# A change to a kernel

A Trainium2 kernel in raw Bass. Each change is traced through the code before it is run; then its result is given, and at the end why.

## The inputs

From the reference program:

~~~python
kernel_name = 'mk_early_fusion_d1_tok_img768_r4_188ae3'
~~~

The reference program's inputs, by name, type and shape:

~~~text
x: float32 [8, 3, 112, 112]
txt: float32 [8, 128, 192]
L0_tok_W: float32 [768, 192]
L0_tok_b: float32 [192]
L0_tok_positions: float32 [1, 192, 14, 14]
L0_tok_cls_embedding: float32 [1, 1, 192]
L0_attn_e: float32 [2, 512, 192]
L0_attn_p: float32 [2, 512, 192]
L0_attn_ln_w: float32 [192]
L0_attn_W_qk: float32 [12, 192]
L0_attn_W_o: float32 [192, 2304]
L0_attn_wte: float32 [50257, 192]
L0_ffn_gate_w: float32 [192, 16]
L0_ffn_gate_b: float32 [16]
L0_ffn_bias: float32 [16]
L0_ffn_Wu: float32 [16, 192, 128]
L0_ffn_bu: float32 [16, 128]
L0_ffn_Wg: float32 [16, 192, 128]
L0_ffn_bg: float32 [16, 128]
L0_ffn_Wd: float32 [16, 128, 192]
L0_ffn_bd: float32 [16, 192]
L0_ffn_sWu: float32 [192, 128]
L0_ffn_sbu: float32 [128]
L0_ffn_sWg: float32 [192, 128]
L0_ffn_sbg: float32 [128]
L0_ffn_sWd: float32 [128, 192]
L0_ffn_sbd: float32 [192]
~~~

## The kernel

This version passes the check below. Parts that the changes do not touch are left out, as marked.

~~~python
from contextlib import ExitStack
import concourse.bass as bass
from concourse import mybir
F32 = mybir.dt.float32
F32R = mybir.dt.float32r
BF16 = mybir.dt.bfloat16
ALU = mybir.AluOpType
ACT = mybir.ActivationFunctionType
AX = mybir.AxisListType
P = 128
EPS = 1e-5
MASKED = -1e30
NEVER = -3e38
class Tally:
    def __init__(self, sem):
        self.sem, self.base, self.n = sem, 0, 0
    @property
    def at(self):
        return self.base + self.n
    def mark(self, ins):
        ins.then_inc(self.sem, 1)
        self.n += 1
    def restart(self, base):
        self.base, self.n = base, 0
def early_fusion_kernel(nc, x, txt, tok_W, tok_b, tok_pos, tok_cls, ln_w, W_qk, W_o, wte,
                        gate_w, gate_b, bias, Wu, bu, Wg, bg, Wd, bd, sWu, sbu, sWg, sbg, sWd, sbd, out):
    B, C, HI, WI = x.shape
    NTXT, E = txt.shape[1:]
    PS = 16
    G = HI // PS
    NIMG = 1 + G * G
    S = NIMG + NTXT
    TAIL = S - P
    NH = W_qk.shape[0]
    EB = E - P
    V = wte.shape[0]
    NE = Wu.shape[0]
    HID = Wu.shape[2]
    PAIRS = B // 2
    GRP = 4
    UPB = NH // GRP
    UPP = 2 * UPB
    SP = P + 64
    CW = 2 * S
    TT = 2 * TAIL
# ... lines 46 to 58 stand in the diff
    ROUTE = 2.5
    NW = NE + 1
    with ExitStack() as ctx:
        def sb(name, shape, dt=F32):
            return ctx.enter_context(nc.sbuf_tensor(name, shape, dt))
        def sem(name):
            return ctx.enter_context(nc.semaphore(name))
        bank = [ctx.enter_context(nc.psum_tensor(f"bank{n}", [P, 512], F32)) for n in range(8)]
        ident = sb("ident", [P, P])
        identb = sb("identb", [P, P], BF16)
        cmask = sb("cmask", [P, P], BF16)
        tmask = sb("tmask", [P, 64], BF16)
        mhalf = sb("mhalf", [P, 4])
# ... lines 72 to 88 stand in the diff
                n *= d
# ... lines 90 to 98 stand in the diff
        lnw = sb("lnw", [P, E])
        gwa = sb("gwa", [P, NE])
        gwb = sb("gwb", [64, NE])
# ... lines 102 to 109 stand in the diff
        z = sb("z", [P, 2, 2, E])
        st = sb("st", [P, 4, 6])
# ... lines 112 to 116 left out
        xa = sb("xa", [P, 2, SP])
        xb = sb("xb", [P, 2, SP])
        qa = part_of(area_a, 0, P, 2, 3, NH, 64)
        qb = part_of(area_b, 0, P, 2, 3, NH, 64)
# ... lines 121 to 123 left out
        pm = sb("pm", [P, 2, GRP, P])
        pt = sb("pt", [P, 2, 2, S])
# ... lines 126 to 132 stand in the diff
        fa = part_of(area_a, 0, P, PAIRS, CW)
        fb = part_of(area_a, PAIRS * CW, P, PAIRS, CW)
        xf = hin[:].rearrange("p b c e -> p (b c e)").rearrange("p (i t e) -> p i t e", i=PAIRS, t=3)
# ... lines 136 to 144 left out
        PAD = 8
# ... lines 146 to 151 stand in the diff
        wrb = sb("wrb", [P, 2, 2, HID])
        wdn = sb("wdn", [P, 2, E])
# ... lines 154 to 160 stand in the diff
        xbh = sb("xbh", [P, PAIRS, CW], F32R)
        xbl = sb("xbl", [P, PAIRS, CW], F32R)
        wah = sb("wah", [P, 2, 2, HID], F32R)
        wal = sb("wal", [P, 2, 2, HID], F32R)
# ... lines 165 to 186 stand in the diff
        s_w2 = sem("s_w2")
# ... lines 188 to 193 left out
        xnT_ready = sem("xnT_ready")
        qa_ready = sem("qa_ready")
        qb_ready = sem("qb_ready")
# ... lines 197 to 209 left out
        ot_act = sem("ot_act")
# ... lines 211 to 217 stand in the diff
        avg_psum = sem("avg_psum")
        avg_ready = sem("avg_ready")
        c_psum = sem("c_psum")
# ... lines 221 to 233 left out
        bias_added = sem("bias_added")
# ... lines 235 to 245 left out
        out_done = sem("out_done")
        dve_own = sem("dve_own")
        pool_own = sem("pool_own")
# ... lines 249 to 273 stand in the diff
            sp.dma_start(gwa[:], gate_w[0:P, :]).then_inc(s_small2, 16)
            sp.dma_start(gwb[:], gate_w[P:E, :]).then_inc(s_small2, 16)
            sp.dma_start(gbb[:], gate_b.rearrange("(a e) -> a e", a=1).broadcast_to([P, NE])).then_inc(s_small2, 16)
# ... lines 277 to 285 stand in the diff
                    sp.dma_start(wrb[0:64, slot, c, :], w[P:E, :]).then_inc(w_in[slot], 16)
                    sp.dma_start(wrb[64:P, slot, c, :], w[P:E, :]).then_inc(w_in[slot], 16)
            def load_down(slot, dn, b1, b2):
                sp.dma_start(wdn[:, slot, :], dn).then_inc(wd_in[slot], 16)
                sp.dma_start(bcol[:, slot, 0:1], b1).then_inc(wd_in[slot], 16)
                sp.dma_start(bcol[:, slot, 1:2], b2).then_inc(wd_in[slot], 16)
# ... lines 292 to 297 left out
            def split_done(k):
                sp.wait_ge(wal_ready, k + 1)
                sp.wait_ge(wbs_ready, k + 1)
# ... lines 301 to 306 left out
            with sp.Fori(0, (NE - 2) // 2) as j:
                sp.wait_ge(down_done, 16 * j + 8)
# ... lines 309 to 311 left out
                sp.wait_ge(down_done, 16 * j + 16)
# ... lines 313 to 315 left out
            sp.wait_ge(down_done, 8 * (NE - 1))
# ... lines 317 to 326 stand in the diff
            wte_v = wte[0:P * WROWS, :].rearrange("(p c r) e -> c p r e", p=P, r=WR)
            own.mark(pool.memset(ident[:], 0.0))
            own.mark(pool.memset(cmask[:], 0.0))
            own.mark(pool.memset(tmask[:], 0.0))
# ... lines 331 to 333 left out
            pool.wait_ge(pool_own, own.at)
            own.mark(pool.affine_select(out=ident[:], in_=ident[:], compare_op=ALU.not_equal, fill=1.0,
                                        base=0, pattern=[[-1, P]], channel_multiplier=1))
            own.mark(pool.affine_select(out=cmask[:], in_=cmask[:], compare_op=ALU.is_ge, fill=MASKED,
                                        base=0, pattern=[[-1, P]], channel_multiplier=1))
# ... lines 339 to 344 stand in the diff
            own.mark(pool.affine_select(out=upper[:], in_=upper[:], compare_op=ALU.is_gt, fill=1.0,
                                        base=64, pattern=[[0, 1]], channel_multiplier=-1))
            own.mark(pool.affine_select(out=sign[:], in_=sign[:], compare_op=ALU.is_gt, fill=-1.0,
                                        base=64, pattern=[[0, 1]], channel_multiplier=-1))
            own.mark(pool.memset(mhalf[:], -0.5))
# ... lines 350 to 407 stand in the diff
                pool.wait_ge(xfT_dve, 2 * i + 2)
                pool.tensor_tensor(xbl[:, i], fb[:, i], xbh[:, i].bitcast(F32), ALU.subtract).then_inc(x_low, 1)
            for i in range(PAIRS - 1):
                rstd(3, PAIRS + i + 1)
# ... lines 412 to 422 left out
            with pool.Fori(0, NE // 2 - 1) as j:
                w_low(0, 2 * j + 2)
                w_low(1, 2 * j + 3)
# ... lines 426 to 454 stand in the diff
                act.activation(xb[0:64, b, :], bank[7][0:64, SP:2 * SP], ACT.Copy).then_inc(xnT_ready, 1)
# ... lines 456 to 467 left out
            def prob_out(u, U):
                act.wait_ge(turned_main, U + 1)
                at = 0 if u < UPB else TAIL
                act.activation(pT0[:, :, at:at + P], bank[2][:, :].rearrange("p (j t) -> p j t", j=GRP),
                               ACT.Copy).then_inc(probT_main, 1)
            def mix_out(u, U):
                g, b = u % UPB, u // UPB
# ... lines 475 to 496 stand in the diff
                    exps(u + 1, U + u + 1)
                    if u >= 1:
                        mix_out(u - 1, U + u - 1)
# ... lines 500 to 505 stand in the diff
                prob_out(5, U + 5)
# ... lines 507 to 512 stand in the diff
            act.wait_ge(avg_psum, 1)
            def features_act(i):
                act.wait_ge(xfT_psum, i + 1)
                act.activation(fa[:, i, :], bank[i % 2][:, 0:CW], ACT.Copy).then_inc(xfT_act, 1)
                act.activation(xah[:, i, :], bank[i % 2][:, 0:CW], ACT.Copy).then_inc(xfT_act, 1)
# ... lines 518 to 527 left out
            act.activation(wah[:, 0], wra[:, 0], ACT.Copy).then_inc(wh_ready, 1)
            act.activation(wbt[:], wrb[:, 0], ACT.Copy, scale=sign[:, 0:1]).then_inc(wh_ready, 1)
# ... lines 530 to 535 left out
            def w_high(slot, loads):
                act.wait_ge(w_in[slot], 16 * WLOADS * loads)
                act.activation(wah[:, slot], wra[:, slot], ACT.Copy).then_inc(wh_ready, 1)
                act.activation(wbt[:], wrb[:, slot], ACT.Copy, scale=sign[:, 0:1]).then_inc(wh_ready, 1)
# ... lines 540 to 557 left out
            for q in range(NT // 4):
# ... lines 559 to 608 stand in the diff
                    pe.wait_ge(xnT_ready, 2 * bt)
                pe.transpose(bank[7][:, 0:P], z[:, b, 0, 0:P], ident[:])
                pe.transpose(bank[7][:, P:SP], z[0:64, b, 1, 0:P], ident[0:64, 0:64])
                pe.transpose(bank[7][0:64, SP:SP + P], z[:, b, 0, P:E], ident[:])
                pe.transpose(bank[7][0:64, SP + P:2 * SP], z[0:64, b, 1, P:E], ident[0:64, 0:64]).then_inc(xnT_psum, 1)
            def scores(u, U):
                g, b = u % UPB, u // UPB
                h = GRP * g
                main = bank[0][:, :].rearrange("p (j t) -> p j t", j=GRP)
# ... lines 618 to 696 left out
            def project(U, between=()):
                pe.wait_ge(ot_act, U + UPP)
                pe.wait_ge(ot_dve, 2 * (U + UPB))
# ... lines 700 to 710 left out
            turn_in(1, 1, 0)
# ... lines 712 to 732 stand in the diff
                for u in range(UPP - 1):
                    queries_in(2 * i + (u + 1) // UPB, (u + 1) % UPB)
                    scores(u + 1, U + u + 1)
                    if u >= 1:
# ... lines 737 to 748 stand in the diff
                if not last:
# ... lines 750 to 752 left out
                if last:
                    pe.wait_ge(s_small2, 96)
# ... lines 755 to 761 stand in the diff
            def products(dst, c, i, k):
                o = dst[:, 0:CW]
# ... lines 764 to 838 left out
        def _(dve):
            own = Tally(dve_own)
# ... lines 841 to 879 stand in the diff
            dve.scalar_tensor_tensor(out=w2a[:], in0=w2a[:], scalar=SCALE, in1=w2a[:], op0=ALU.mult,
                                     op1=ALU.mult).then_inc(s_w2, 1)
# ... lines 882 to 891 stand in the diff
                    own.mark(dve.bn_stats(st[0:src.shape[0], t, :], src))
                dve.wait_ge(dve_own, own.at)
# ... lines 894 to 896 left out
                dve.wait_ge(dve_own, own.at)
                dve.tensor_scalar(ve[:, 0:n], mv[:, 0:n, 1], add, None, ALU.add).then_inc(var_ready, 1)
            def norm_begin(h):
                stats_begin([h[:, 0, 0, :], h[:, 0, 1, :], h[:, 1, 0, :], h[:, 1, 1, :]], EPS * EPS / (1.0 + EPS))
            def norm_end(i, h):
                dve.wait_ge(rstd_ready, i + 1)
                for b in range(2):
# ... lines 904 to 906 left out
                    dve.wait_ge(dve_own, own.at)
                    dve.tensor_tensor(z[:, b], z[:, b], lnw[:].rearrange("p (a e) -> p a e", a=1)
                                      .broadcast_to([P, 2, E]), ALU.mult).then_inc(z_ready, 1)
# ... lines 910 to 912 left out
            def queries(b, bt, groups=range(UPB)):
                dve.wait_ge(xnT_ready, 2 * bt + 2)
                for h in range(GRP * groups[0], GRP * (groups[-1] + 1)):
                    last = dve.tensor_scalar(qa[:, b, :, h, :], xa[:, b, :].rearrange("p (c t) -> p c t", c=3),
                                             w2a[:, h:h + 1], None, ALU.mult)
                    if h % GRP == GRP - 1:
                        last.then_inc(qa_ready, 1)
# ... lines 920 to 938 left out
            def tails_out(u, U):
                at = P if u < UPB else 0
# ... lines 941 to 953 left out
            def residual(i):
                for t in range(3):
                    dve.wait_ge(wo_done, 2 * i + (1 if t < 2 else 2))
                    n, m = COLS[t][1], t // 2
                    src = bank[4][:, t * E:(t + 1) * E] if t < 2 else bank[5][0:n, 0:E]
# ... lines 959 to 988 left out
            def w_stack(slot, k):
                dve.wait_ge(wh_ready, 2 * k + 2)
                dve.scalar_tensor_tensor(out=wbs[:, slot], in0=wrb[:, slot], scalar=upper[:, 0:1],
                                         in1=wbt[:].bitcast(F32), op0=ALU.mult, op1=ALU.add).then_inc(wbs_ready, 1)
            def fuse(n, st_):
# ... lines 994 to 998 left out
                dve.scalar_tensor_tensor(out=hidT[:, sl, 0:CW], in0=bank[2 + sl][:, 0:CW],
                                         scalar=bcol[:, (n // PAIRS) % 2, 1:2], in1=sil[:, sl, :], op0=ALU.add,
                                         op1=ALU.mult).then_inc(hid_ready, 1)
            def features_out(i):
# ... lines 1003 to 1017 stand in the diff
                    divide(u, U + u)
                    maxima(u + 1, U + u + 1)
                    if u >= 1:
# ... lines 1021 to 1037 stand in the diff
                        if u == 3:
                            keep(0, i + 1)
                            queries(0, 2 * i + 2, [0])
                        if u == 4:
                            queries(0, 2 * i + 2, [1, 2])
                divide(5, U + 5)
# ... lines 1044 to 1049 stand in the diff
                mix_out(5, U + 5)
                if not last:
# ... lines 1052 to 1084 left out
            def rows(v, n):
# ... lines 1086 to 1098 left out
            def first_four(v, n):
# ... lines 1100 to 1108 left out
                side, step = 0, 1
                while step < n:
                    link(dve.tensor_tensor(scan[:, 1 - side, :, PAD:PAD + n], scan[:, side, :, PAD:PAD + n],
                                           scan[:, side, :, PAD - step:PAD - step + n], ALU.add))
                    side, step = 1 - side, 2 * step
# ... lines 1114 to 1132 left out
            def gather(n, st_, e):
                sl, i = n % 2, n % PAIRS
                for t in range(3):
# ... lines 1136 to 1138 left out
                    src = bank[4 + sl][:, t * E:(t + 1) * E] if t < 2 else bank[6 + sl][0:TT, 0:E]
# ... lines 1140 to 1206 left out
~~~

## The check

Each version is built for the chip and then run in the instruction-level simulator with its race detector on. The run must end, and the outputs must be finite and agree with the reference within bounds. A version can fail by a data race, a semaphore race, a deadlock, NaN or inf, wrong values, a read of memory that it has not written, or a refusal by the build. The simulator fills memory that was never written with NaN and refuses most reads of bytes that still belong to an earlier tile.

## Change 1, to the kernel above

~~~diff
--- before.py
+++ after.py
@@ -46,13 +46,15 @@
     COLS = [(0, P), (CW - P, P), (P, TT)]
     NCH = NH * E // P
     SCALE = float(E) ** -0.5
-    KC = C * PS * PS // P
-    BG = B * G
+    IMG = HI * WI // PS
+    HALF = PS // 2
+    PATCH = C * PS
     WROWS = V // P
-    WR = 49
+    WR = 14
+    NCHUNK = WROWS // WR
     WREST = V - P * WROWS
-    assert TAIL <= 64 and EB == 64 and HID == P and WROWS == WR * B and NH == GRP * UPB
-    assert PAIRS == 4
+    assert TAIL <= 64 and EB == 64 and HID == P and WROWS == WR * NCHUNK and NH == GRP * UPB
+    assert PAIRS == 4 and PATCH == 48 and G * G <= 64
     NT = 3 * PAIRS
     TG = NE // 2
     TOPK = 4
@@ -72,17 +74,18 @@
         vmean = sb("vmean", [P, 1])
         nregi = sb("nregi", [P, 2], mybir.dt.int32)
         nregf = sb("nregf", [P, 2])
-        firsthalf = sb("firsthalf", [P, 1])
+        shift = sb("shift", [P, 2])
         nreg = sb("nreg", [P, 2])
         nnreg = sb("nnreg", [P, 2])
         upper = sb("upper", [P, 1])
         sign = sb("sign", [P, 1])
-        wtok = sb("wtok", [P, KC, E])
+        wtok = sb("wtok", [2 * PATCH, HALF, E])
         tokb = sb("tokb", [P, 2])
         posr = sb("posr", [P, 2, 4 * G * G])
-        posx = sb("posx", [P, 2, G, B, G])
+        posx = sb("posx", [P, 2, P])
+        postab = sb("postab", [P, E])
         area_a = sb("area_a", [P, 2 * NH * SP])
-        area_b = sb("area_b", [P, C * PS * WI])
+        area_b = sb("area_b", [P, 2 * NH * SP])
         def part_of(area, at, *shape):
             n = 1
             for d in shape[1:]:
@@ -90,9 +93,8 @@
             names = "abcd"[:len(shape) - 1]
             dims = {c: d for c, d in zip(names, shape[1:])}
             return area[0:shape[0], at:at + n].rearrange(f"p ({' '.join(names)}) -> p {' '.join(names)}", **dims)
-        wo_raw = part_of(area_a, 0, P, 2, NCH, P)
-        xpat = part_of(area_b, 0, BG, C, G, PS * PS)
         woT = sb("woT", [P, NCH, E])
+        wo_low = sb("wo_low", [64, NCH, P])
         wqk = sb("wqk", [NH, E])
         w2a = sb("w2a", [P, NH])
         w2b = sb("w2b", [64, NH])
@@ -102,8 +104,6 @@
         gbb = sb("gbb", [P, NE])
         rbias = sb("rbias", [P, NE])
         bdx = sb("bdx", [NW, E])
-        patT = sb("patT", [P, 2, KC, BG])
-        emb = sb("emb", [BG, G, E])
         hin = sb("hin", [P, B, 2, E])
         htail = sb("htail", [P, PAIRS, E])
         R = sb("R", [P, NT, E])
@@ -126,7 +126,10 @@
         pT0 = sb("pT0", [P, GRP, S])
         pT1 = sb("pT1", [P, GRP, TAIL])
         oT = sb("oT", [P, NCH, CW])
-        ximg = oT[0:BG].rearrange("p c t -> p (c t)")[:, 0:C * PS * WI].rearrange("p (c w) -> p c w", c=C)
+        xflat = oT[0:2 * PATCH].rearrange("p c t -> p (c t)")[:, 0:B * IMG]
+        ximg = xflat.rearrange("p (b s) -> p b s", b=B)
+        wo_raw = [R[:].rearrange("p t e -> p (t e)").rearrange("p (c k) -> p c k", c=NCH), wo_low]
+        wbar = sb("wbar", [P, 3, E])
         wrest = sb("wrest", [P, E])
         avg = sb("avg", [P, 2])
         cbc = sb("cbc", [P, E])
@@ -146,6 +149,7 @@
         scan = sb("scan", [P, 2, NT, PAD + NE])
         wts = sb("wts", [P, NT, NW])
         wT = part_of(area_b, 0, NW, NT, P)
+        emb_bank = [bank[n] for n in (6, 5, 3, 2)]
         wT_bank = [bank[n] for n in (0, 2, 1)]
         bias_bank = [bank[n] for n in (3, 0, 2, 1, 4, 6)]
         wra = sb("wra", [P, 2, 2, HID])
@@ -154,7 +158,7 @@
         bcol = sb("bcol", [P, 2, 2])
         sil = part_of(area_b, NT * P, P, 2, CW)
         hidT = sb("hidT", [P, 2, CW])
-        with nc.sbuf_tensor("wacc", [P, WR, E], F32) as wacc:
+        with nc.sbuf_tensor("wacc", [P, 2, WR, E], F32) as wacc:
             pass
         xah = sb("xah", [P, PAIRS, CW], F32R)
         xal = sb("xal", [P, PAIRS, CW], F32R)
@@ -165,22 +169,19 @@
         wbs = sb("wbs", [P, 2, 2, HID], F32R)
         wbt = sb("wbt", [P, 2, HID], F32R)
         s_const = sem("s_const")
-        s_x = sem("s_x")
+        s_x = [sem(f"s_x{i}") for i in range(PAIRS)]
+        s_shift = sem("s_shift")
         s_tokw = sem("s_tokw")
-        s_xpat = sem("s_xpat")
         s_pos = sem("s_pos")
         s_wo = sem("s_wo")
         s_small = sem("s_small")
         s_small2 = sem("s_small2")
-        s_text = sem("s_text")
-        s_emb = [sem("s_emb_first"), sem("s_emb_rest")]
+        s_text = [sem("s_text_first"), sem("s_text_rest")]
         s_zero = sem("s_zero")
         s_posx = sem("s_posx")
         s_posps = sem("s_posps")
-        s_patps = sem("s_patps")
-        s_patT = sem("s_patT")
         s_embps = sem("s_embps")
-        s_embsb = sem("s_embsb")
+        s_hin = sem("s_hin")
         s_wops = sem("s_wops")
         s_woT = sem("s_woT")
         s_wqps = sem("s_wqps")
@@ -211,7 +212,8 @@
         ot_dve = sem("ot_dve")
         wo_done = sem("wo_done")
         proj_read = sem("proj_read")
-        wte_in = sem("wte_in")
+        wte_in = [sem("wte_in_even"), sem("wte_in_odd")]
+        wbar_ready = sem("wbar_ready")
         wte_rest = sem("wte_rest")
         wsum_ready = sem("wsum_ready")
         wte_fold = sem("wte_fold")
@@ -249,25 +251,33 @@
         WLOADS = 6
         DLOADS = 3
         block = ctx.enter_context(nc.Block())
+        def image_in(queue, b):
+            for c in range(C):
+                at = (0, PS, 4 * PS)[c]
+                queue.dma_start(ximg[at:at + PS, b].rearrange("p (g w) -> p g w", g=G),
+                                x[b, c].rearrange("(g p) w -> p g w", p=PS)).then_inc(s_x[b // 2], 16)
+            queue.dma_start(ximg[5 * PS:6 * PS, b].rearrange("p (g w) -> p g w", g=G)[:, :, 0:WI - HALF],
+                            x[b, C - 1].rearrange("(g p) w -> p g w", p=PS)[:, :, HALF:WI]).then_inc(s_x[b // 2], 16)
         @block.sync
         def _(sp):
-            sp.dma_start(tokb[:, 0:1], tok_b[0:P].rearrange("(e a) -> e a", a=1)).then_inc(s_pos, 16)
-            sp.dma_start(tokb[0:64, 1:2], tok_b[P:E].rearrange("(e a) -> e a", a=1)).then_inc(s_pos, 16)
-            for b in range(B // 2):
-                sp.dma_start(ximg[b * G:(b + 1) * G, :, :],
-                             x[b].rearrange("c (g p) w -> g c (p w)", p=PS)).then_inc(s_x, 16)
-            sp.dma_start(wtok[:], tok_W.rearrange("(k p) e -> p k e", p=P)).then_inc(s_tokw, 16)
-            sp.wait_ge(s_zero, 2)
             TM = P - NIMG
-            for b in range(B):
-                sp.dma_start(hin[0:1, b, 0, :], tok_cls[0]).then_inc(s_text, 16)
-                sp.dma_start(hin[NIMG:P, b, 0, :], txt[b, 0:TM, :]).then_inc(s_text, 16)
-                sp.dma_start(hin[0:TAIL, b, 1, :], txt[b, TM:NTXT, :]).then_inc(s_text, 16)
-                sp.dma_start(htail[TAIL * (b % 2):TAIL * (b % 2) + TAIL, b // 2, :], txt[b, TM:NTXT, :]).then_inc(s_text, 16)
-            sp.wait_ge(s_x, 16 * B)
+            def text_in(n, b0, b1):
+                sp.dma_start(hin[NIMG:P, b0:b1, 0, :], txt[b0:b1, 0:TM, :].rearrange("b t e -> t b e")).then_inc(s_text[n], 16)
+                sp.dma_start(hin[0:TAIL, b0:b1, 1, :], txt[b0:b1, TM:NTXT, :].rearrange("b t e -> t b e")).then_inc(s_text[n], 16)
+            image_in(sp, 0)
+            sp.wait_ge(s_zero, 1)
+            text_in(0, 0, 2)
+            sp.dma_start(hin[NIMG - 1:NIMG, :, 0, :], tok_cls[0].rearrange("a (c e) -> a c e", c=1)
+                         .broadcast_to([1, B, E])).then_inc(s_text[0], 16)
+            for b in range(2, B, 2):
+                image_in(sp, b)
+            text_in(1, 2, B)
+            tails = txt[:, TM:NTXT, :].rearrange("(i k) t e -> k t i e", k=2)
+            for k in range(2):
+                sp.dma_start(htail[TAIL * k:TAIL * k + TAIL, :, :], tails[k]).then_inc(s_text[1], 16)
             for part, rows in ((0, P), (1, 64)):
                 src = W_o[P * part:P * part + rows, :].rearrange("o (q j e) -> o q j e", q=NH // 2, j=2)
-                dst = wo_raw[0:rows, part].rearrange("o (q c) e -> o q c e", c=3)
+                dst = wo_raw[part][0:rows].rearrange("o (q c) e -> o q c e", c=3)
                 for j in range(2):
                     sp.dma_start(dst[:, :, j, :], src[:, :, j, 0:P]).then_inc(s_wo, 16)
                     sp.dma_start(dst[:, :, 2, 64 * j:64 * j + 64], src[:, :, j, P:E]).then_inc(s_wo, 16)
@@ -277,9 +287,6 @@
             sp.dma_start(rbias[:], bias.rearrange("(a e) -> a e", a=1).broadcast_to([P, NE])).then_inc(s_small2, 16)
             sp.dma_start(bdx[0:NE, :], bd).then_inc(s_small2, 16)
             sp.dma_start(bdx[NE:NW, :], sbd.rearrange("(a e) -> a e", a=1)).then_inc(s_small2, 16)
-            sp.wait_ge(s_embsb, G)
-            for b in range(B):
-                sp.dma_start(hin[1:NIMG, b, 0, :], emb[b * G:(b + 1) * G, :, :]).then_inc(s_emb[min(b // 2, 1)], 16)
             def load_in(slot, up, gt):
                 for c, w in enumerate((up, gt)):
                     sp.dma_start(wra[:, slot, c, :], w[0:P, :]).then_inc(w_in[slot], 16)
@@ -317,10 +324,10 @@
             routed_down(0, NE - 1)
             for i in range(PAIRS):
                 sp.wait_ge(bias_added, (3 * i + 2) // 2 + 1)
-                for k in range(2):
-                    sp.dma_start(out[2 * i + k, 0:P, :], R[:, 3 * i + k, :]).then_inc(out_done, 16)
-                    sp.dma_start(out[2 * i + k, P:S, :], R[TAIL * k:TAIL * k + TAIL, 3 * i + 2, :]).then_inc(out_done, 16)
-            sp.wait_ge(out_done, 16 * 4 * PAIRS)
+                both, main = slice(2 * i, 2 * i + 2), slice(3 * i, 3 * i + 2)
+                sp.dma_start(out[both, 1:NIMG, :].rearrange("b t e -> t b e"), R[0:NIMG - 1, main, :]).then_inc(out_done, 16)
+                sp.dma_start(out[both, NIMG:P, :].rearrange("b t e -> t b e"), R[NIMG:P, main, :]).then_inc(out_done, 16)
+            sp.wait_ge(out_done, 16 * 5 * PAIRS)
         @block.gpsimd
         def _(pool):
             own = Tally(pool_own)
@@ -339,6 +346,11 @@
             own.mark(pool.affine_select(out=tmask[0:64, :], in_=tmask[0:64, :], compare_op=ALU.is_ge, fill=MASKED,
                                         base=0, pattern=[[-1, 64]], channel_multiplier=1))
             pool.wait_ge(pool_own, own.at)
+            own.mark(pool.affine_select(out=cmask[:], in_=cmask[:], compare_op=ALU.not_equal, fill=MASKED,
+                                        base=-(NIMG - 1), pattern=[[0, P]], channel_multiplier=1))
+            pool.wait_ge(pool_own, own.at)
+            own.mark(pool.memset(cmask[:, NIMG - 1:NIMG], 0.0))
+            pool.wait_ge(pool_own, own.at)
             own.mark(pool.affine_select(out=tmask[64:P, :], in_=tmask[64:P, :], compare_op=ALU.is_ge, fill=MASKED,
                                         base=0, pattern=[[-1, 64]], channel_multiplier=1))
             pool.wait_ge(pool_own, own.at)
@@ -350,58 +362,51 @@
             own.mark(pool.memset(vmean[:], 1.0 / V))
             own.mark(pool.iota(nregi[:, 0:1], pattern=[[0, 1]], base=1, channel_multiplier=1))
             own.mark(pool.iota(nregi[:, 1:2], pattern=[[0, 1]], base=P + 1 - TAIL, channel_multiplier=1))
-            own.mark(pool.memset(firsthalf[:], 0.0))
+            own.mark(pool.memset(shift[:], 0.0))
             pool.wait_ge(pool_own, own.at)
-            own.mark(pool.affine_select(out=firsthalf[:], in_=firsthalf[:], compare_op=ALU.is_ge, fill=float(TAIL),
+            own.mark(pool.affine_select(out=shift[:, 0:1], in_=shift[:, 0:1], compare_op=ALU.is_ge, fill=1.0,
+                                        base=-(NIMG - 1), pattern=[[0, 1]], channel_multiplier=1))
+            own.mark(pool.affine_select(out=shift[:, 1:2], in_=shift[:, 1:2], compare_op=ALU.is_ge, fill=float(TAIL),
                                         base=-TAIL, pattern=[[0, 1]], channel_multiplier=1))
+            pool.wait_ge(pool_own, own.at)
+            own.mark(pool.affine_select(out=shift[:, 0:1], in_=shift[:, 0:1], compare_op=ALU.not_equal,
+                                        fill=-float(NIMG - 1), base=-(NIMG - 1), pattern=[[0, 1]], channel_multiplier=1))
             own.mark(pool.tensor_copy(identb[:], ident[:]))
             own.mark(pool.tensor_copy(nregf[:], nregi[:]))
             pool.wait_ge(pool_own, own.at)
-            own.mark(pool.tensor_tensor(nregf[:, 1:2], nregf[:, 1:2], firsthalf[:], ALU.add))
-            pool.wait_ge(pool_own, own.at)
-            for i in range(PAIRS):
-                own.mark(pool.memset(R[:, 3 * i + 2, :], 0.0))
+            own.mark(pool.tensor_tensor(nregf[:], nregf[:], shift[:], ALU.add))
             pool.wait_ge(pool_own, own.at)
             pool.memset(wts[:], 1.0).then_inc(s_const, 1)
-            pool.wait_ge(s_wo, 16 * 8)
-            pool.dma_start(wacc[:], wte_v[0]).then_inc(wte_in, 16)
+            def add_rows(c):
+                side = c % 2
+                if c >= 2:
+                    pool.wait_ge(wte_in[side], 16 * (c // 2))
+                    pool.dma_start(wacc[:, side], wte_v[c], accum_op=ALU.add,
+                                   max_dma_last_dim=4 * WR * E // 2).then_inc(wte_in[side], 16)
+                else:
+                    pool.dma_start(wacc[:, side], wte_v[c]).then_inc(wte_in[side], 16)
+            pool.wait_ge(s_x[0], 128)
+            pool.wait_ge(s_tokw, 64)
             pool.dma_start(wrest[0:WREST, :], wte[P * WROWS:V, :]).then_inc(wte_rest, 16)
             def rstd(n, count):
                 pool.wait_ge(var_ready, count)
                 pool.tensor_tensor(rs[:, 0:n], ve[:, 0:n], mhalf[:, 0:n], ALU.pow).then_inc(rstd_ready, 1)
-            def batch(bt, b):
-                pool.wait_ge(xnT_ready, 2 * bt + 2)
-                for h in range(0, NH, GRP):
-                    for c in range(3):
-                        last = pool.tensor_tensor(
-                            qb[0:64, b, c, h:h + GRP, :],
-                            xb[0:64, b, 64 * c:64 * c + 64].rearrange("p (a t) -> p a t", a=1).broadcast_to([64, GRP, 64]),
-                            w2b[:, h:h + GRP].rearrange("p (h a) -> p h a", a=1).broadcast_to([64, GRP, 64]), ALU.mult)
-                    last.then_inc(qb_ready, 1)
-            def add_rows(c):
-                pool.wait_ge(wte_in, 16 * c)
-                pool.dma_start(wacc[:], wte_v[bass.ds(c, 1)].rearrange("a p r e -> (a p) r e"),
-                               accum_op=ALU.add, max_dma_last_dim=4 * WR * E // 6).then_inc(wte_in, 16)
-            pool.wait_ge(s_w2, 2)
+            add_rows(0)
+            add_rows(1)
             rstd(4, 1)
             rstd(4, 2)
-            batch(1, 1)
-            add_rows(1)
-            with pool.Fori(0, PAIRS - 2) as i:
-                batch(2 * i + 2, 0)
-                add_rows(3 * i + 2)
-                batch(2 * i + 3, 1)
-                rstd(4, i + 3)
-                add_rows(3 * i + 3)
-                add_rows(3 * i + 4)
-            batch(B - 2, 0)
-            batch(B - 1, 1)
-            pool.wait_ge(wte_in, 16 * B)
-            pool.dma_start(wacc[:, 0:24, :], wacc[:, 24:48, :], accum_op=ALU.add,
-                           max_dma_last_dim=4 * 24 * E // 3).then_inc(wte_fold, 16)
-            pool.wait_ge(wte_fold, 16)
-            pool.dma_start(wacc[:, 0:12, :], wacc[:, 12:24, :], accum_op=ALU.add,
-                           max_dma_last_dim=4 * 12 * E // 2).then_inc(wte_fold, 16)
+            for c in range(2, 10):
+                add_rows(c)
+            rstd(4, 3)
+            for c in range(10, 18):
+                add_rows(c)
+            rstd(4, 4)
+            for c in range(18, NCHUNK):
+                add_rows(c)
+            for side in range(2):
+                pool.wait_ge(wte_in[side], 8 * NCHUNK)
+            pool.dma_start(wacc[:, 0], wacc[:, 1], accum_op=ALU.add,
+                           max_dma_last_dim=4 * WR * E // 2).then_inc(wte_fold, 16)
             def x_lows(i):
                 pool.wait_ge(xfT_act, 2 * i + 2)
                 pool.tensor_tensor(xal[:, i], fa[:, i], xah[:, i].bitcast(F32), ALU.subtract).then_inc(x_low, 1)
@@ -426,29 +431,19 @@
             w_low(0, NE)
         @block.scalar
         def _(act):
+            for g in range(2):
+                src = tok_W.rearrange("(q g k) e -> g q k e", g=2, k=HALF)[g]
+                act.dma_start(wtok[2 * PS * g:2 * PS * g + 2 * PS], src[0:2 * PS]).then_inc(s_tokw, 16)
+                act.dma_start(wtok[4 * PS + PS * g:5 * PS + PS * g], src[2 * PS:PATCH]).then_inc(s_tokw, 16)
+            image_in(act, 1)
             act.dma_start(posr[:, 0, :], tok_pos[0, 0:P].rearrange("d h w -> d (h w)")).then_inc(s_pos, 16)
             act.dma_start(posr[0:64, 1, :], tok_pos[0, P:E].rearrange("d h w -> d (h w)")).then_inc(s_pos, 16)
-            for b in range(B // 2, B):
-                act.dma_start(ximg[b * G:(b + 1) * G, :, :],
-                              x[b].rearrange("c (g p) w -> g c (p w)", p=PS)).then_inc(s_x, 16)
+            act.dma_start(tokb[:, 0:1], tok_b[0:P].rearrange("(e a) -> e a", a=1)).then_inc(s_pos, 16)
+            act.dma_start(tokb[0:64, 1:2], tok_b[P:E].rearrange("(e a) -> e a", a=1)).then_inc(s_pos, 16)
             act.dma_start(wqk[:], W_qk).then_inc(s_small, 16)
             act.dma_start(lnw[:], ln_w.rearrange("(a e) -> a e", a=1).broadcast_to([P, E])).then_inc(s_small, 16)
-            act.wait_ge(s_x, 16 * B)
-            act.activation(xpat[:, 1].rearrange("t g (r w) -> t g r w", w=PS),
-                           ximg[:, 1].rearrange("t (r g w) -> t g r w", g=G, w=PS), ACT.Copy).then_inc(s_xpat, 1)
-            act.activation(xpat[:, 2].rearrange("t g (r w) -> t g r w", w=PS)[:, :, PS // 2:PS],
-                           ximg[:, 2].rearrange("t (r g w) -> t g r w", g=G, w=PS)[:, :, PS // 2:PS],
-                           ACT.Copy).then_inc(s_xpat, 1)
-            for g in range(G):
-                act.wait_ge(s_patps, g + 1)
-                if g >= 2:
-                    act.wait_ge(s_embps, g - 1)
-                act.activation(patT[:, g % 2], bank[g % 2][:, 0:KC * BG].rearrange("p (k t) -> p k t", k=KC),
-                               ACT.Copy).then_inc(s_patT, 1)
-            for c in range(NCH):
-                act.wait_ge(s_wops, c + 1)
-                act.activation(woT[:, c, :], bank[4 + c % 2][:, 0:E],
-                               ACT.Copy).then_inc(s_woT if c + 1 < NCH else proj_read, 1)
+            for b in range(3, B, 2):
+                image_in(act, b)
             def turn_out(b, bt):
                 act.wait_ge(xnT_psum, bt + 1)
                 act.activation(xa[:, b, :], bank[7][:, 0:SP], ACT.Copy).then_inc(xnT_ready, 1)
@@ -475,22 +470,26 @@
                 act.wait_ge(pv_done, 3 * U + 1)
                 act.activation(oT[:, 6 * g:6 * g + 2, b * S:(b + 1) * S],
                                bank[4][:, 0:2 * S].rearrange("p (j t) -> p j t", j=2), ACT.Copy).then_inc(ot_act, 1)
+            def queries_b(b, bt, groups):
+                for g in groups:
+                    for h in range(GRP * g, GRP * g + GRP):
+                        last = act.activation(qb[0:64, b, :, h, :], xb[0:64, b, :].rearrange("p (c t) -> p c t", c=3),
+                                              ACT.Copy, scale=w2b[:, h:h + 1])
+                    last.then_inc(qb_ready, 1)
             turn_out(0, 0)
             act.wait_ge(xnT_ready, 2)
             act.wait_ge(s_w2, 2)
-            for h in range(NH):
-                last = act.activation(qb[0:64, 0, :, h, :], xb[0:64, 0, :].rearrange("p (c t) -> p c t", c=3), ACT.Copy,
-                                      scale=w2b[:, h:h + 1])
-                if h % GRP == GRP - 1:
-                    last.then_inc(qb_ready, 1)
+            queries_b(0, 0, [0])
             turn_out(1, 1)
+            queries_b(0, 0, [1])
             exps(0, 0)
+            queries_b(0, 0, [2])
+            for c in range(0, NCH, 2):
+                act.wait_ge(s_wops, c // 2 + 1)
+                act.activation(woT[:, c:c + 2, :], bank[4 + (c // 2) % 2][:, 0:2 * E].rearrange("p (c e) -> p c e", c=2),
+                               ACT.Copy).then_inc(s_woT if c + 2 < NCH else proj_read, 1)
             act.wait_ge(xnT_ready, 4)
-            for h in range(NH):
-                last = act.activation(qa[:, 1, :, h, :], xa[:, 1, :].rearrange("p (c t) -> p c t", c=3), ACT.Copy,
-                                      scale=w2a[:, h:h + 1])
-                if h % GRP == GRP - 1:
-                    last.then_inc(qa_ready, 1)
+            queries_b(1, 1, range(UPB))
             def pair(i, last):
                 U = UPP * i
                 for u in range(UPP - 1):
@@ -500,6 +499,9 @@
                     if u == 3 and not last:
                         turn_out(0, 2 * i + 2)
                     prob_out(u, U + u)
+                    if u == 4 and not last:
+                        act.wait_ge(xnT_ready, 4 * i + 6)
+                        queries_b(0, 2 * i + 2, [0, 1])
                 mix_out(4, U + 4)
                 if not last:
                     turn_out(1, 2 * i + 3)
@@ -507,6 +509,10 @@
                 if not last:
                     exps(0, U + 6)
                 mix_out(5, U + 5)
+                if not last:
+                    act.wait_ge(xnT_ready, 4 * i + 8)
+                    queries_b(0, 2 * i + 2, [2])
+                    queries_b(1, 2 * i + 3, range(UPB))
             with act.Fori(0, PAIRS - 1) as i:
                 pair(i, False)
             pair(PAIRS - 1, True)
@@ -559,50 +565,44 @@
                 act.wait_ge(wT_psum, q + 1)
                 act.activation(wT[:, 4 * q:4 * q + 4, :], wT_bank[q][0:NW, :].rearrange("p (t r) -> p t r", t=4),
                                ACT.Copy).then_inc(wT_ready, 1)
+            for i in range(PAIRS):
+                act.wait_ge(bias_added, (3 * i + 2) // 2 + 1)
+                both, main = slice(2 * i, 2 * i + 2), slice(3 * i, 3 * i + 2)
+                act.dma_start(out[both, 0:1, :].rearrange("b t e -> t b e"), R[NIMG - 1:NIMG, main, :]).then_inc(out_done, 16)
+                for k in range(2):
+                    act.dma_start(out[2 * i + k, P:S, :], R[TAIL * k:TAIL * k + TAIL, 3 * i + 2, :]).then_inc(out_done, 16)
         @block.tensor
         def _(pe):
             pe.wait_ge(s_const, 1)
-            pe.wait_ge(s_pos, 64)
-            pe.wait_ge(s_posx, 2)
-            for g in range(G):
-                o = bank[4 + g // 2][0:BG, (g % 2) * E:(g % 2 + 1) * E]
-                pe.matmul(o[:, 0:P], posx[:, 0, g].rearrange("p b h -> p (b h)"), ident[:], start=True, stop=True)
-                last = pe.matmul(o[:, P:E], posx[0:64, 1, g].rearrange("p b h -> p (b h)"), ident[0:64, 0:64],
-                                 start=True, stop=True)
-            last.then_inc(s_posps, 1)
-            pe.wait_ge(s_xpat, 4)
-            def patch_turn(g):
-                if g >= 2:
-                    pe.wait_ge(s_patT, g - 1)
-                for k in range(KC):
-                    src = xpat[:, k // 2, g, (k % 2) * P:(k % 2) * P + P]
-                    last = pe.transpose(bank[g % 2][:, k * BG:(k + 1) * BG], src, ident[0:BG, 0:BG])
-                last.then_inc(s_patps, 1)
-            def patch_embed(g):
-                o = bank[2 + g % 2]
-                pe.wait_ge(s_patT, g + 1)
-                if g >= 2:
-                    pe.wait_ge(s_embsb, g - 1)
-                for k in range(KC):
-                    last = pe.matmul(o[0:BG, 0:E], patT[:, g % 2, k, :], wtok[:, k, :], start=(k == 0), stop=(k == KC - 1))
+            pe.wait_ge(s_small, 32)
+            pe.transpose(bank[7][:, 0:NH], wqk[:, 0:P], ident[0:NH, 0:NH])
+            pe.transpose(bank[7][0:64, NH:2 * NH], wqk[:, P:E], ident[0:NH, 0:NH]).then_inc(s_wqps, 1)
+            pe.wait_ge(s_posx, 1)
+            pe.transpose(bank[4][:, 0:P], posx[:, 0, :], ident[:])
+            pe.transpose(bank[4][:, P:E], posx[0:64, 1, :], ident[0:64, 0:64]).then_inc(s_posps, 1)
+            def embed(i):
+                pe.wait_ge(s_x[i], 128)
+                pe.wait_ge(s_shift, i + 1)
+                for k in range(HALF):
+                    for half in range(2):
+                        tokens = ximg[:, 2 * i + half, k:k + PS * (G * G - 1) + 1:PS]
+                        last = pe.matmul(emb_bank[i][64 * half:64 * half + G * G, 0:E], tokens, wtok[:, k, :],
+                                         start=(k == 0), stop=(k == HALF - 1))
                 last.then_inc(s_embps, 1)
-            patch_turn(0)
-            pe.wait_ge(s_tokw, 16)
-            for g in range(G):
-                if g + 1 < G:
-                    patch_turn(g + 1)
-                patch_embed(g)
-            pe.wait_ge(s_small, 32)
-            pe.transpose(bank[6][:, 0:NH], wqk[:, 0:P], ident[0:NH, 0:NH])
-            pe.transpose(bank[6][0:64, NH:2 * NH], wqk[:, P:E], ident[0:NH, 0:NH]).then_inc(s_wqps, 1)
-            pe.wait_ge(s_wo, 16 * 8)
-            for c in range(NCH):
-                if c >= 2:
-                    pe.wait_ge(s_woT, c - 1)
-                for part, rows in ((0, P), (1, 64)):
-                    last = pe.transpose(bank[4 + c % 2][:, part * P:part * P + rows], wo_raw[0:rows, part, c, :],
-                                        ident[0:rows, 0:rows])
-                last.then_inc(s_wops, 1)
+            def output_weights():
+                pe.wait_ge(s_wo, 16 * 8)
+                pe.wait_ge(s_hin, 2)
+                for c in range(NCH):
+                    if c >= 4 and c % 2 == 0:
+                        pe.wait_ge(s_woT, c // 2 - 1)
+                    for part, rows in ((0, P), (1, 64)):
+                        last = pe.transpose(bank[4 + (c // 2) % 2][:, (c % 2) * E + part * P:(c % 2) * E + part * P + rows],
+                                            wo_raw[part][0:rows, c, :], ident[0:rows, 0:rows])
+                    if c % 2:
+                        last.then_inc(s_wops, 1)
+            pe.wait_ge(s_tokw, 64)
+            embed(0)
+            embed(1)
             def turn_in(b, bt, i):
                 pe.wait_ge(z_ready, 2 * i + b + 1)
                 if not isinstance(bt, int) or bt:
@@ -712,21 +712,24 @@
             pe.wait_ge(s_pad, 3)
             queries_in(0, 0)
             scores(0, 0)
+            embed(2)
+            embed(3)
+            output_weights()
             def mean():
                 pe.wait_ge(wsum_ready, 1)
                 pe.wait_ge(wte_rest, 16)
                 pe.wait_ge(xnT_ready, 2 * B)
-                parts = [wacc[:, r, :] for r in (0, 1, 2, WR - 1)] + [wrest[:]]
+                parts = [wacc[:, 0, r, :] for r in range(4)] + [wrest[:]]
                 for o, at, m in ((bank[7][:, 0:1], 0, P), (bank[7][0:64, 1:2], P, 64), (bank[7][64:P, 1:2], P, 64)):
                     for k, part in enumerate(parts):
                         last = pe.matmul(o, part[:, at:at + m], vmean[:], start=(k == 0), stop=(k == len(parts) - 1))
                 last.then_inc(avg_psum, 1)
             def mean_projected():
                 pe.wait_ge(avg_ready, 1)
-                for c in range(NCH):
-                    m = 0 if c % 3 < 2 else 1
-                    last = pe.matmul(bank[7][:, E:2 * E], avg[:, m:m + 1].broadcast_to([P, P]), woT[:, c, :],
-                                     start=(c == 0), stop=(c == NCH - 1))
+                pe.wait_ge(wbar_ready, 1)
+                for c in range(3):
+                    last = pe.matmul(bank[7][:, E:2 * E], avg[:, c // 2:c // 2 + 1].broadcast_to([P, P]), wbar[:, c, :],
+                                     start=(c == 0), stop=(c == 2))
                 last.then_inc(c_psum, 1)
             def pair(i, last):
                 U = UPP * i
@@ -737,12 +740,12 @@
                         mix(u - 1, U + u - 1, i)
                     if u == 3 and not last:
                         turn_in(0, 2 * i + 2, i + 1)
-                    if u == 3 and last:
+                    if u == 4 and last:
                         mean()
-                    if u == 4 and last:
-                        mean_projected()
                     turn_probs(u, U + u)
                 mix(4, U + 4, i)
+                if last:
+                    mean_projected()
                 if not last:
                     turn_in(1, 2 * i + 3, i + 1)
                 turn_probs(5, U + 5)
@@ -755,7 +758,8 @@
                     project(U, (((turn_ffn, 0),), ((turn_ffn, 1), (gate, 0), (turn_ffn, 2)), ((gate, 1),)))
                 else:
                     project(U)
-            pe.wait_ge(s_woT, NCH - 1)
+            pe.wait_ge(s_woT, NCH // 2 - 1)
+            pe.wait_ge(s_hin, PAIRS)
             with pe.Fori(0, PAIRS - 1) as i:
                 pair(i, False)
             pair(PAIRS - 1, True)
@@ -841,39 +845,26 @@
             def link(ins):
                 own.mark(ins)
                 dve.wait_ge(dve_own, own.at)
-            dve.memset(hin[:], 0.0).then_inc(s_zero, 1)
-            dve.memset(htail[:], 0.0).then_inc(s_zero, 1)
+            dve.memset(hin[:, :, 1, :], 0.0).then_inc(s_zero, 1)
+            own.mark(dve.memset(posx[:], 0.0))
             own.mark(dve.memset(lg[:], 0.0))
             own.mark(dve.memset(scan[:], 0.0))
             own.mark(dve.memset(mv[:], 1.0))
             dve.memset(xb[64:P], 0.0).then_inc(s_pad, 1)
             dve.memset(pT1[:], 0.0).then_inc(s_pad, 1)
             dve.memset(qb[64:P], 0.0).then_inc(s_pad, 1)
+            dve.wait_ge(dve_own, own.at)
             dve.wait_ge(s_pos, 64)
             for part, rows in ((0, P), (1, 64)):
-                grid = posr[0:rows, part, :].rearrange("p (h a w c) -> p h a w c", h=G, a=2, c=2)
-                for g in range(G):
-                    src = grid[:, :, 0, g, 0].rearrange("p (a h) -> p a h", a=1).broadcast_to([rows, B, G])
-                    last = dve.tensor_scalar(posx[0:rows, part, g], src, tokb[0:rows, part:part + 1], None, ALU.add)
-                last.then_inc(s_posx, 1)
+                grid = posr[0:rows, part, :].rearrange("p (h a w c) -> p h a w c", h=G, a=2, c=2)[:, :, 0, :, 0]
+                for at in (0, 64):
+                    last = dve.tensor_scalar(posx[0:rows, part, at:at + G * G].rearrange("p (h w) -> p h w", h=G), grid,
+                                             tokb[0:rows, part:part + 1], None, ALU.add)
+            last.then_inc(s_posx, 1)
             dve.wait_ge(s_const, 1)
             own.mark(dve.reciprocal(nreg[:], nregf[:]))
             dve.wait_ge(dve_own, own.at)
             own.mark(dve.tensor_scalar(nnreg[:], nreg[:], -1.0, None, ALU.mult))
-            dve.wait_ge(s_x, 16 * B)
-            dve.tensor_copy(xpat[:, 0].rearrange("t g (r w) -> t g r w", w=PS),
-                            ximg[:, 0].rearrange("t (r g w) -> t g r w", g=G, w=PS)).then_inc(s_xpat, 1)
-            dve.tensor_copy(xpat[:, 2].rearrange("t g (r w) -> t g r w", w=PS)[:, :, 0:PS // 2],
-                            ximg[:, 2].rearrange("t (r g w) -> t g r w", g=G, w=PS)[:, :, 0:PS // 2]).then_inc(s_xpat, 1)
-            dve.wait_ge(s_posps, 1)
-            for g in range(0, G, 2):
-                n = min(2, G - g)
-                own.mark(dve.tensor_copy(emb[:, g:g + n, :],
-                                         bank[4 + g // 2][0:BG, 0:n * E].rearrange("p (g e) -> p g e", g=n)))
-            dve.wait_ge(dve_own, own.at)
-            for g in range(G):
-                dve.wait_ge(s_embps, g + 1)
-                dve.tensor_tensor(emb[:, g, :], bank[2 + g % 2][0:BG, 0:E], emb[:, g, :], ALU.add).then_inc(s_embsb, 1)
             dve.wait_ge(s_wqps, 1)
             link(dve.tensor_copy(w2a[:], bank[6][:, 0:NH]))
             link(dve.tensor_copy(w2b[:], bank[6][0:64, NH:2 * NH]))
@@ -882,10 +873,20 @@
             dve.scalar_tensor_tensor(out=w2b[:], in0=w2b[:], scalar=SCALE, in1=w2b[:], op0=ALU.mult,
                                      op1=ALU.mult).then_inc(s_w2, 1)
             dve.wait_ge(s_w2, 2)
-            dve.wait_ge(s_text, 16 * 4 * B)
-            dve.wait_ge(s_emb[0], 32)
+            dve.wait_ge(s_posps, 1)
+            link(dve.tensor_copy(postab[:], bank[4][:, 0:E]))
             dve.wait_ge(s_small, 32)
             link(dve.tensor_scalar(lnw[:], lnw[:], (1.0 + EPS) ** -0.5, None, ALU.mult))
+            def shift_in(i):
+                dve.wait_ge(s_x[i], 128)
+                at, n = 2 * i * IMG, 2 * IMG - HALF
+                dve.tensor_copy(xflat[2 * PS:4 * PS, at:at + n], xflat[0:2 * PS, at + HALF:at + HALF + n]).then_inc(s_shift, 1)
+            def embeds_out(i):
+                dve.wait_ge(s_embps, i + 1)
+                for half in range(2):
+                    rows = slice(64 * half, 64 * half + G * G)
+                    last = dve.tensor_tensor(hin[0:G * G, 2 * i + half, 0, :], emb_bank[i][rows, 0:E], postab[rows, :], ALU.add)
+                last.then_inc(s_hin, 1)
             def stats_begin(tiles, add):
                 n = len(tiles)
                 for t, src in enumerate(tiles):
@@ -1003,15 +1004,27 @@
                 dve.wait_ge(xfT_psum, i + 1)
                 dve.tensor_copy(fb[:, i, :], bank[2 + i % 2][:, 0:CW]).then_inc(xfT_dve, 1)
                 dve.tensor_copy(xbh[:, i, :], bank[2 + i % 2][:, 0:CW]).then_inc(xfT_dve, 1)
+            shift_in(0)
+            shift_in(1)
+            embeds_out(0)
+            dve.wait_ge(s_text[0], 48)
+            dve.wait_ge(s_hin, 1)
             norm_begin(hin[:, 0:2])
+            embeds_out(1)
             norm_end(0, hin[:, 0:2])
-            queries(0, 0)
+            queries(0, 0, [0])
+            shift_in(2)
+            shift_in(3)
+            queries(0, 0, [1, 2])
             keep(0, 0)
             keep(1, 0)
-            dve.wait_ge(s_emb[1], 16 * (B - 2))
+            dve.wait_ge(s_text[1], 64)
+            dve.wait_ge(s_hin, 2)
             norm_begin(hin[:, 2:4])
             maxima(0, 0)
-            dve.wait_ge(xnT_ready, 4)
+            embeds_out(2)
+            embeds_out(3)
+            queries(1, 1)
             def pair(i, last, norms):
                 U = UPP * i
                 for u in range(UPP - 1):
@@ -1021,17 +1034,18 @@
                         mix_out(u - 1, U + u - 1)
                     tails_out(u, U + u)
                     if last:
-                        if u == 2:
-                            dve.wait_ge(wte_fold, 32)
-                            link(dve.tensor_tensor(wacc[:, 0:6, :], wacc[:, 0:6, :], wacc[:, 6:12, :], ALU.add))
-                            dve.tensor_tensor(wacc[:, 0:3, :], wacc[:, 0:3, :], wacc[:, 3:6, :],
+                        if u == 1:
+                            dve.tensor_reduce(wbar[:], woT[:].rearrange("p (q c) o -> p c o q", c=3), AX.X,
+                                              ALU.add).then_inc(wbar_ready, 1)
+                        if u == 3:
+                            rows = wacc[:, 0]
+                            dve.wait_ge(wte_fold, 16)
+                            link(dve.tensor_tensor(rows[:, 0:7, :], rows[:, 0:7, :], rows[:, 7:14, :], ALU.add))
+                            dve.tensor_tensor(rows[:, 0:3, :], rows[:, 0:3, :], rows[:, 4:7, :],
                                               ALU.add).then_inc(wsum_ready, 1)
-                        if u == 3:
+                        if u == 4:
                             dve.wait_ge(avg_psum, 1)
                             dve.tensor_copy(avg[:], bank[7][:, 0:2]).then_inc(avg_ready, 1)
-                        if u == 4:
-                            dve.wait_ge(c_psum, 1)
-                            link(dve.tensor_copy(cbc[:], bank[7][:, E:2 * E]))
                     if not last:
                         if u == 1:
                             norm_end(i + 1, hin[:, 2 * i + 2:2 * i + 4] if isinstance(i, int) else hin[:, bass.ds(2 * i + 2, 2)])
@@ -1044,6 +1058,8 @@
                 mix_out(4, U + 4)
                 tails_out(5, U + 5)
                 if last:
+                    dve.wait_ge(c_psum, 1)
+                    link(dve.tensor_copy(cbc[:], bank[7][:, E:2 * E]))
                     correct(0)
                 if not last:
                     maxima(0, U + 6)
~~~

### Trace

1. The diff in order.
- Constants: IMG, HALF, PATCH, WR=14 and NCHUNK replace KC and BG.
- Buffers: shift, wtok, posx, postab, wo_low and wbar are new or reshaped; ximg lies over oT; wo_raw[0] lies over R; area_b is resized; patT, emb and xpat go.
- emb_bank is banks 6, 5, 3, 2. wacc becomes two sides of 14 rows.
- Semaphores: s_x per pair, s_shift, s_text as two, s_hin, wte_in as two, wbar_ready.
- sync: image, text and W_o loads, and output stores. gpsimd: cmask and shift building, and the add_rows chain.
- scalar: wtok loads, images, woT evacuation in pairs, queries_b, stores.
- tensor: wqk transposes into bank 7, posx transposes into bank 4, embed(i), output_weights, mean.
- vector: memsets, posx, postab, shift_in, embeds_out, wbar, wacc fold.

2. Image loads. Each image has three channel DMAs plus one shifted DMA, each adding 16 to `s_x[b // 2]`. Two images give 8 x 16 = 128, which matches `wait_ge(s_x[i], 128)`. With G*G <= 64 and PS = 16, HI = 112 gives G = 7 and IMG = 784. Is an unwritten column read from partitions 80 to 95, where each 112-column group is filled only to column 103? The tokens are `k:k + PS * (G * G - 1) + 1:PS` with k <= 7, so within a group the largest column is 7 + 96 = 103. All are written. For partitions 32 to 63, shift_in copies 2*784 - 8 = 1560 columns starting at 2*i*784, and the largest token column is 784 + 775 = 1559. That is the last one copied, so the question closes.

3. Text. `s_text[0]` receives two loads and the cls load, 48 in all. `s_text[1]` receives two loads and two tails, 64. Both match the vector waits. Only `hin[:, :, 1, :]` is zeroed; main rows 0 to 48 come from embeds_out, row 49 from cls and rows 50 to 127 from text, so every row has a writer. The `s_zero` wait covers the overlap of the memset with the tail text.

4. Embedding matmuls. For image half 0 the output partitions are 0 to 48, and for half 1 they are 64 to 112, in the same bank. Do the two open groups clear each other? The Trainium skill (PSUM page) states that a first matmul clears the bank only over the 32-partition quadrants it writes: quadrants 0 and 1 against 2 and 3. They are disjoint, so each group keeps its sums.

5. The wqk path. The tensor queue now has `pe.transpose(bank[7][:, 0:NH], wqk[:, 0:P], ...)` and `pe.transpose(bank[7][0:64, NH:2 * NH], ...).then_inc(s_wqps, 1)`. The vector queue has, unchanged, `dve.wait_ge(s_wqps, 1)`, `link(dve.tensor_copy(w2a[:], bank[6][:, 0:NH]))` and `link(dve.tensor_copy(w2b[:], bank[6][0:64, NH:2 * NH]))`. The writer is bank 7 and the reader is bank 6. Who writes bank 6 before that read?

6. Tensor instructions in program order up to that point are wqk into bank 7, posx into bank 4, then embed(0). embed(0) goes to `emb_bank[0]`, which is bank 6, but it first waits `s_shift >= 1`. The only increments of s_shift are in shift_in, which the vector queue reaches after w2a, w2b, postab and lnw. Each copy is followed by a wait on dve_own inside link, so the w2a read has completed before shift_in(0) is issued. embed(0) therefore cannot have written bank 6 when the copy reads it, on any schedule.

7. Could this instead be a race between embed(0) and the copy? The chain copy, link, shift_in(0), `s_shift`, embed(0) orders the read before the write, so no race arises there. Other bank 6 users, such as the FFN parts, follow in the tensor queue after the startup waits. The old posps, patch and wo code did not use bank 6 either; the wqk transposes were its first writer and they have moved. The bank 6 bytes are never written when read, and the simulator holds NaN in them.

8. Wte sums. WROWS = WR * NCHUNK; with V = 50257, WROWS = 392 = 14 * 28, so NCHUNK = 28. Each side gets 14 loads, 224 = 8 * 28, as waited. Chunk 2 waits 16 and chunk 27 waits 16 * 13 = 208, each the full count of the earlier DMA on that side. The fold is 14 rows to 7, then rows 0 to 2 plus rows 4 to 6, leaving rows 0 to 3, which `range(4)` reads.

9. woT. There are 18 blocks in 9 pairs on banks 4 and 5. Eight increments go to s_woT and one to proj_read. The tensor wait at c = 4 is s_woT >= 1, and at c = 16 it is 7. `wait_ge(s_hin, 2)` covers the embed(1) read of bank 5, and the postab copy of bank 4 precedes those increments on the vector queue.

10. Stores. sync adds 2 per pair and scalar 3 per pair, 20 * 16 in all, equal to `16 * 5 * PAIRS`. At pair 3 both queues wait on bias_added >= 6.

11. Space: wacc falls from 49 to 28 rows of 768 bytes, and patT and emb go. The new wbar, postab and wo_low are small beside that, and no limit is approached on the printed lines.

12. Weighing. The counts checked in steps 2, 3, 8, 9 and 10 agree. The bank 6 read of step 6 is certain on every schedule and comes very early, before any embedding. The forecast is a read of PSUM that no instruction has written; NaN in w2a and the queries is the next most likely label.

Verdict before the run: it reads memory that it has not written, or goes out of bounds (chance of passing: 3 in 100).

### Result

The version read memory that it had not written, or went out of bounds.

~~~text
RuntimeError: Attempt to read data for psum tensor bank6 (id: 7) accessed memory that's uninitialized
~~~

## Trying a fix

Step 5 found the fault: the message's `bank6` is the source of the `w2a` copy, while the `wqk` transposes now write `bank[7]`. The repair must join writer and reader. Both vector copies should read `bank[7]`, which keeps the change's new placement and leaves bank 6 to `embed(0)`.

~~~diff
--- before.py
+++ after.py
@@ -867,6 +867,6 @@
             own.mark(dve.tensor_scalar(nnreg[:], nreg[:], -1.0, None, ALU.mult))
             dve.wait_ge(s_wqps, 1)
-            link(dve.tensor_copy(w2a[:], bank[6][:, 0:NH]))
-            link(dve.tensor_copy(w2b[:], bank[6][0:64, NH:2 * NH]))
+            link(dve.tensor_copy(w2a[:], bank[7][:, 0:NH]))
+            link(dve.tensor_copy(w2b[:], bank[7][0:64, NH:2 * NH]))
             dve.scalar_tensor_tensor(out=w2a[:], in0=w2a[:], scalar=SCALE, in1=w2a[:], op0=ALU.mult,
                                      op1=ALU.mult).then_inc(s_w2, 1)
~~~

`s_wqps` orders both transposes before both copies, and their columns and partitions match. The next printed writer of bank 7 is `turn_in`, which waits for `z_ready`; the vector queue raises that only after both linked copies. No count or buffer size changes. The remaining risk is a later fault hidden by this early stop, likely in the reuse of `R` as `wo_raw[0]` or in left-out users of the embedding banks. The printed counts agree, so a pass is favoured. Chance of passing: 84 in 100.

The patched version passed the check.

The pass confirms that making both copies read `bank[7]` removes the early stop, and the check met no further fault; the patched version was not run on a chip. The patch cures the fault, adds no wait and gives up nothing. Sending the transposes back to bank 6 would also mend it, since `embed(0)` waits for `s_shift`. The forecast's risk about other users of `R` and of the embedding banks rested on left-out lines.

## Why change 1 failed

The check's rule decides it: a vector copy, as here, needs the bytes it reads already written. Before the change, the transposes and the copies both named bank 6, behind `s_wqps`.

A chip would be harmed: the Trainium skill (PSUM page) says PSUM keeps what the previous kernel left and reads 0.0 in a fresh process, so the query scales would be wrong. Not run on a chip.

The trace in hindsight. Steps 5 and 6 decided it, with the right cause.

Step 7 is false where it says the old code "did not use bank 6 either" and that the wqk transposes "were its first writer". The old position matmuls wrote `bank[4 + g // 2]`, which is bank 6 for g = 4 and 5.

Step 11 is false in "small beside that": `wbar`, `postab` and `wo_low` take 2304 + 768 + 9216 = 12288 bytes per partition, against 16128 less for `wacc` and 8064 for `patT` and `emb`.

HI = 112 and V = 50257 stand in the input list; 392 rows follows from the old assert, 49 * 8. The patched version leaves the lines of steps 2 to 4 and 8 to 11 unchanged, and the check found no fault there.

To carry over. When a change moves a PSUM result to another bank, compare the bank and columns in every consumer behind the same semaphore, including unchanged lines: the wait can be right while the address is stale.
